# Layer-0 crosswise attention: scores run one step further ahead, and the max-row loads are tracked per head

A Trainium2 kernel in raw Bass, reviewed for correctness before it was run.

## The reference

~~~python
import numpy as np
import jax
import jax.numpy as jnp
def _softmax(x, axis=-1):
    return jax.nn.softmax(x, axis=axis)
def _gelu(x):
    return jax.nn.gelu(x, approximate=True)
def _silu(x):
    return jax.nn.silu(x)
def _sigmoid(x):
    return jax.nn.sigmoid(x)
def _layernorm(x, axis=-1, eps=1e-05):
    m = jnp.mean(x, axis=axis, keepdims=True)
    v = jnp.var(x, axis=axis, keepdims=True)
    return (x - m) / jnp.sqrt(v + eps)
def _scatter_add(tgt, idx, src, axis=0):
    return tgt.at[idx].add(src)
def _segment_sum(src, seg, n):
    return jax.ops.segment_sum(src, seg, n)
kernel_name = 'mk_flamingo_gated_d2_seqx_r8_46d15c'
def setup_inputs(seed: int=0):
    np.random.seed(seed)
    _w = jnp.asarray
    def _rec_inputs():
        import jax
        import jax.numpy as jnp
        _rk = jax.random.key(seed)
        x = 7.22e-05 + 1 * jax.random.normal(jax.random.fold_in(_rk, 1), (2, 256, 128), jnp.float32)
        _lenS = 256 - jax.random.randint(jax.random.fold_in(_rk, 7), (2,), 0, max(1, 256 // 4) + 1, jnp.int32)
        _lenS2 = 512 - jax.random.randint(jax.random.fold_in(_rk, 8), (2,), 0, max(1, 512 // 4) + 1, jnp.int32)
        _ctx_1024P = jax.random.normal(jax.random.fold_in(_rk, 11), (2, 16, 128), jnp.float32)
        _ctx_1024c = jax.random.dirichlet(jax.random.fold_in(_rk, 511), 0.3 * jnp.ones((16,), jnp.float32), (2, 512))
        _ctx_1024t = jnp.einsum('bsk,bkd->bsd', _ctx_1024c, _ctx_1024P)
        _ctx_1024t = _ctx_1024t * jax.lax.rsqrt(jnp.mean(jnp.square(_ctx_1024t)) + 1e-12) * 0.953939
        ctx_1024 = 4.13588e-05 + 0.999923 * (_ctx_1024t + 0.3 * jax.random.normal(jax.random.fold_in(_rk, 611), (2, 512, 128), jnp.float32))
        _validS = jnp.arange(256)[None, :] < _lenS[:, None]
        _validS2 = jnp.arange(512)[None, :] < _lenS2[:, None]
        _causal = jnp.tril(jnp.ones((256, 256), dtype=bool))
        mask_1x1xSxS2_bk0 = jnp.logical_not(jnp.broadcast_to(_validS2[0:1, None, None, :], (1, 1, 256, 512)))
        mask_BxSxS2_bk1 = jnp.broadcast_to(_validS2[:, None, :], (2, 256, 512))
        _g = jax.random.normal(jax.random.fold_in(_rk, 9001), (2, 2), jnp.float32)
        _g = jnp.sign(_g) * jnp.maximum(jnp.abs(_g), 1.0) + (_g == 0) * 1.0
        g_xattn = _g[0]
        g_ffn = _g[1]
        return (x, ctx_1024, mask_1x1xSxS2_bk0, mask_BxSxS2_bk1, g_xattn, g_ffn)
    x, ctx_1024, mask_1x1xSxS2_bk0, mask_BxSxS2_bk1, g_xattn, g_ffn = _rec_inputs()
    def _L0_xattn_setup():
        import jax, jax.numpy as jnp
        import numpy as np
        import math
        EMBED_DIM = 128
        NUM_HEADS = 16
        HEAD_DIM = EMBED_DIM // NUM_HEADS
        B, S = (4, 256)
        key = jax.random.key(seed)
        ks = jax.random.split(key, 7)
        std = math.sqrt(2.0 / EMBED_DIM)
        inp = {'query': jax.random.normal(ks[0], (B, S, EMBED_DIM), dtype=jnp.float32), 'key': jax.random.normal(ks[1], (B, S, EMBED_DIM), dtype=jnp.float32), 'value': jax.random.normal(ks[2], (B, S, EMBED_DIM), dtype=jnp.float32), 'Wq': jax.random.normal(ks[3], (EMBED_DIM, EMBED_DIM), dtype=jnp.float32) * std, 'bq': jnp.zeros((EMBED_DIM,), dtype=jnp.float32), 'Wk': jax.random.normal(ks[4], (EMBED_DIM, EMBED_DIM), dtype=jnp.float32) * std, 'bk': jnp.zeros((EMBED_DIM,), dtype=jnp.float32), 'Wv': jax.random.normal(ks[5], (EMBED_DIM, EMBED_DIM), dtype=jnp.float32) * std, 'bv': jnp.zeros((EMBED_DIM,), dtype=jnp.float32), 'Wo': jax.random.normal(ks[6], (EMBED_DIM, EMBED_DIM), dtype=jnp.float32) * std, 'bo': jnp.zeros((EMBED_DIM,), dtype=jnp.float32), 'mask': jnp.tril(jnp.ones((S, S), dtype=bool))[None, None, :, :]}
        return inp
    _L0_xattn_all = _L0_xattn_setup()
    _L0_xattn_in = {k: v for k, v in _L0_xattn_all.items() if k in ('Wq', 'bq', 'Wk', 'bk', 'Wv', 'bv', 'Wo', 'bo')}
    del _L0_xattn_all
    def _L0_ffn_setup():
        import jax, jax.numpy as jnp
        import numpy as np
        IN_FEATURES = 128
        ACT_BITS = 4
        def _hadamard(size: int) -> np.ndarray:
            h = np.array([[1.0]], dtype=np.float64)
            while h.shape[0] < size:
                h = np.block([[h, h], [h, -h]])
            return (h / np.sqrt(size)).astype(np.float32)
        def _quantize_activations(x, bits=ACT_BITS):
            pos = 2 ** (bits - 1) - 1
            neg = 2 ** (bits - 1)
            scale = jnp.clip(jnp.max(jnp.abs(jax.lax.stop_gradient(x)), axis=-1, keepdims=True), 1e-05) / pos
            q = jnp.clip(jnp.round(x / scale), -neg, pos) * scale
            return x + jax.lax.stop_gradient(q - x)
        def _ternary_quantize_ste(w):
            scale = jnp.clip(jnp.mean(jnp.abs(jax.lax.stop_gradient(w)), axis=1, keepdims=True), 1e-05)
            n = w / scale
            tern = jnp.where(n > 0.5, 1.0, jnp.where(n < -0.5, -1.0, 0.0))
            q = tern * scale
            return w + jax.lax.stop_gradient(q - w)
        key = jax.random.key(seed)
        k1, k2 = jax.random.split(key)
        x = jax.random.normal(k1, (8, 1024, IN_FEATURES), dtype=jnp.float32)
        bound = 1.0 / np.sqrt(IN_FEATURES)
        weight = jax.random.uniform(k2, (128, IN_FEATURES), dtype=jnp.float32, minval=-bound, maxval=bound)
        return {'x': x, 'weight': weight}
    _L0_ffn_all = _L0_ffn_setup()
    _L0_ffn_in = {k: v for k, v in _L0_ffn_all.items() if k in ('weight',)}
    del _L0_ffn_all
    def _L1_xattn_setup():
        import jax, jax.numpy as jnp
        import numpy as np
        D_MODEL = 128
        NUM_HEADS = 16
        D_K = 64
        D_V = 64
        B, L = (2, 256)
        key = jax.random.key(seed)
        ks = jax.random.split(key, 12)
        std_qk = np.sqrt(2.0 / (D_MODEL + D_K)).astype(np.float32)
        std_v = np.sqrt(2.0 / (D_MODEL + D_V)).astype(np.float32)
        return {'input_Q': jax.random.normal(ks[0], (B, L, D_MODEL), jnp.float32), 'input_K': jax.random.normal(ks[1], (B, L, D_MODEL), jnp.float32), 'input_V': jax.random.normal(ks[2], (B, L, D_MODEL), jnp.float32), 'attn_mask': jax.random.randint(ks[3], (B, L, L), 0, 2).astype(jnp.bool_), 'W_Q': std_qk * jax.random.normal(ks[4], (NUM_HEADS * D_K, D_MODEL), jnp.float32), 'b_Q': jnp.zeros((NUM_HEADS * D_K,), jnp.float32), 'W_K': std_qk * jax.random.normal(ks[5], (NUM_HEADS * D_K, D_MODEL), jnp.float32), 'b_K': jnp.zeros((NUM_HEADS * D_K,), jnp.float32), 'W_V': std_v * jax.random.normal(ks[6], (NUM_HEADS * D_V, D_MODEL), jnp.float32), 'b_V': jnp.zeros((NUM_HEADS * D_V,), jnp.float32), 'W_out': std_v * jax.random.normal(ks[7], (D_MODEL, NUM_HEADS * D_V), jnp.float32), 'b_out': jnp.zeros((D_MODEL,), jnp.float32)}
    _L1_xattn_all = _L1_xattn_setup()
    _L1_xattn_in = {k: v for k, v in _L1_xattn_all.items() if k in ('W_Q', 'b_Q', 'W_K', 'b_K', 'W_V', 'b_V', 'W_out', 'b_out')}
    del _L1_xattn_all
    def _L1_ffn_setup():
        import jax, jax.numpy as jnp
        import numpy as np
        TOP_K = 4
        CAP_FACTOR = 4
        def swiglu(x, w1, w2, w3):
            return jax.nn.silu(x @ w1) * (x @ w3) @ w2
        key = jax.random.key(seed)
        ks = jax.random.split(key, 8)
        B, S, D, H, E = (2, 256, 128, 64, 32)
        Hs = 2 * H
        sd = lambda *sh: 1.0 / np.sqrt(sh[-2])
        x = jax.random.normal(ks[0], (B, S, D), dtype=jnp.float32)
        Wg = jax.random.normal(ks[1], (D, E), dtype=jnp.float32) * (1.0 / np.sqrt(D))
        W1 = jax.random.normal(ks[2], (E, D, H), dtype=jnp.float32) * (1.0 / np.sqrt(D))
        W3 = jax.random.normal(ks[3], (E, D, H), dtype=jnp.float32) * (1.0 / np.sqrt(D))
        W2 = jax.random.normal(ks[4], (E, H, D), dtype=jnp.float32) * (1.0 / np.sqrt(H))
        Ws1 = jax.random.normal(ks[5], (D, Hs), dtype=jnp.float32) * (1.0 / np.sqrt(D))
        Ws3 = jax.random.normal(ks[6], (D, Hs), dtype=jnp.float32) * (1.0 / np.sqrt(D))
        Ws2 = jax.random.normal(ks[7], (Hs, D), dtype=jnp.float32) * (1.0 / np.sqrt(Hs))
        return {'x': x, 'Wg': Wg, 'W1': W1, 'W2': W2, 'W3': W3, 'Ws1': Ws1, 'Ws2': Ws2, 'Ws3': Ws3}
    _L1_ffn_all = _L1_ffn_setup()
    _L1_ffn_in = {k: v for k, v in _L1_ffn_all.items() if k in ('Wg', 'W1', 'W2', 'W3', 'Ws1', 'Ws2', 'Ws3')}
    del _L1_ffn_all
    return {'x': x, 'ctx_1024': ctx_1024, 'mask_1x1xSxS2_bk0': mask_1x1xSxS2_bk0, 'mask_BxSxS2_bk1': mask_BxSxS2_bk1, 'g_xattn': g_xattn, 'g_ffn': g_ffn, 'L0_xattn_Wq': _L0_xattn_in['Wq'], 'L0_xattn_bq': _L0_xattn_in['bq'], 'L0_xattn_Wk': _L0_xattn_in['Wk'], 'L0_xattn_bk': _L0_xattn_in['bk'], 'L0_xattn_Wv': _L0_xattn_in['Wv'], 'L0_xattn_bv': _L0_xattn_in['bv'], 'L0_xattn_Wo': _L0_xattn_in['Wo'], 'L0_xattn_bo': _L0_xattn_in['bo'], 'L0_ffn_weight': _L0_ffn_in['weight'], 'L1_xattn_W_Q': _L1_xattn_in['W_Q'], 'L1_xattn_b_Q': _L1_xattn_in['b_Q'], 'L1_xattn_W_K': _L1_xattn_in['W_K'], 'L1_xattn_b_K': _L1_xattn_in['b_K'], 'L1_xattn_W_V': _L1_xattn_in['W_V'], 'L1_xattn_b_V': _L1_xattn_in['b_V'], 'L1_xattn_W_out': _L1_xattn_in['W_out'], 'L1_xattn_b_out': _L1_xattn_in['b_out'], 'L1_ffn_Wg': _L1_ffn_in['Wg'], 'L1_ffn_W1': _L1_ffn_in['W1'], 'L1_ffn_W2': _L1_ffn_in['W2'], 'L1_ffn_W3': _L1_ffn_in['W3'], 'L1_ffn_Ws1': _L1_ffn_in['Ws1'], 'L1_ffn_Ws2': _L1_ffn_in['Ws2'], 'L1_ffn_Ws3': _L1_ffn_in['Ws3']}
def reference(x, ctx_1024, mask_1x1xSxS2_bk0, mask_BxSxS2_bk1, g_xattn, g_ffn, L0_xattn_Wq, L0_xattn_bq, L0_xattn_Wk, L0_xattn_bk, L0_xattn_Wv, L0_xattn_bv, L0_xattn_Wo, L0_xattn_bo, L0_ffn_weight, L1_xattn_W_Q, L1_xattn_b_Q, L1_xattn_W_K, L1_xattn_b_K, L1_xattn_W_V, L1_xattn_b_V, L1_xattn_W_out, L1_xattn_b_out, L1_ffn_Wg, L1_ffn_W1, L1_ffn_W2, L1_ffn_W3, L1_ffn_Ws1, L1_ffn_Ws2, L1_ffn_Ws3):
    import jax
    import jax.numpy as jnp
    def _L0_xattn_ref(query, key, value, Wq, bq, Wk, bk, Wv, bv, Wo, bo, mask):
        import jax, jax.numpy as jnp
        import numpy as np
        import math
        EMBED_DIM = 128
        NUM_HEADS = 16
        HEAD_DIM = EMBED_DIM // NUM_HEADS
        B, S = (4, 256)
        Bt, St, E = query.shape
        H, D = (NUM_HEADS, HEAD_DIM)
        q = (query @ Wq.T + bq).reshape(Bt, St, H, D).transpose(0, 2, 1, 3)
        k = (key @ Wk.T + bk).reshape(Bt, -1, H, D).transpose(0, 2, 1, 3)
        v = (value @ Wv.T + bv).reshape(Bt, -1, H, D).transpose(0, 2, 1, 3)
        scores = jnp.einsum('bhqd,bhkd->bhqk', q, k) / math.sqrt(D)
        neg_inf = jnp.asarray(jnp.finfo(scores.dtype).min, scores.dtype)
        scores = jnp.where(mask, scores, neg_inf)
        attention = jax.nn.softmax(scores, axis=-1)
        out = jnp.einsum('bhqk,bhkd->bhqd', attention, v)
        out = out.transpose(0, 2, 1, 3).reshape(Bt, St, E)
        return out @ Wo.T + bo
    def _L0_ffn_ref(x, weight):
        import jax, jax.numpy as jnp
        import numpy as np
        IN_FEATURES = 128
        ACT_BITS = 4
        def _hadamard(size: int) -> np.ndarray:
            h = np.array([[1.0]], dtype=np.float64)
            while h.shape[0] < size:
                h = np.block([[h, h], [h, -h]])
            return (h / np.sqrt(size)).astype(np.float32)
        def _quantize_activations(x, bits=ACT_BITS):
            pos = 2 ** (bits - 1) - 1
            neg = 2 ** (bits - 1)
            scale = jnp.clip(jnp.max(jnp.abs(jax.lax.stop_gradient(x)), axis=-1, keepdims=True), 1e-05) / pos
            q = jnp.clip(jnp.round(x / scale), -neg, pos) * scale
            return x + jax.lax.stop_gradient(q - x)
        def _ternary_quantize_ste(w):
            scale = jnp.clip(jnp.mean(jnp.abs(jax.lax.stop_gradient(w)), axis=1, keepdims=True), 1e-05)
            n = w / scale
            tern = jnp.where(n > 0.5, 1.0, jnp.where(n < -0.5, -1.0, 0.0))
            q = tern * scale
            return w + jax.lax.stop_gradient(q - w)
        H = jnp.asarray(_hadamard(IN_FEATURES))
        xh = x @ H
        xq = _quantize_activations(xh)
        wq = _ternary_quantize_ste(weight)
        return jnp.einsum('bsi,oi->bso', xq, wq)
    def _L1_xattn_ref(input_Q, input_K, input_V, attn_mask, W_Q, b_Q, W_K, b_K, W_V, b_V, W_out, b_out):
        import jax, jax.numpy as jnp
        import numpy as np
        D_MODEL = 128
        NUM_HEADS = 16
        D_K = 64
        D_V = 64
        B, L = (2, 256)
        batch = input_Q.shape[0]
        Q = (input_Q @ W_Q.T + b_Q).reshape(batch, -1, NUM_HEADS, D_K).transpose(0, 2, 1, 3)
        K = (input_K @ W_K.T + b_K).reshape(batch, -1, NUM_HEADS, D_K).transpose(0, 2, 1, 3)
        V = (input_V @ W_V.T + b_V).reshape(batch, -1, NUM_HEADS, D_V).transpose(0, 2, 1, 3)
        scores = jnp.einsum('bhqd,bhkd->bhqk', Q, K) / np.sqrt(D_K).astype(np.float32)
        scores = jnp.where(attn_mask[:, None, :, :], jnp.float32(-10000.0), scores)
        attn = jax.nn.softmax(scores, axis=-1)
        out = jnp.einsum('bhqk,bhkd->bhqd', attn, V)
        out = out.transpose(0, 2, 1, 3).reshape(batch, -1, NUM_HEADS * D_V)
        return out @ W_out.T + b_out
    def _L1_ffn_ref(x, Wg, W1, W2, W3, Ws1, Ws2, Ws3):
        import jax, jax.numpy as jnp
        import numpy as np
        TOP_K = 4
        CAP_FACTOR = 4
        def swiglu(x, w1, w2, w3):
            return jax.nn.silu(x @ w1) * (x @ w3) @ w2
        B, S, D = x.shape
        E = Wg.shape[1]
        T = B * S
        xf = x.reshape(T, D)
        scores = jax.nn.softmax(xf @ Wg, axis=-1)
        weights, indices = jax.lax.top_k(scores, TOP_K)
        P = T * TOP_K
        pair_expert = indices.reshape(-1)
        pair_token = jnp.repeat(jnp.arange(T), TOP_K)
        pair_weight = weights.reshape(-1).astype(xf.dtype)
        C = CAP_FACTOR * P // E
        y = jnp.zeros_like(xf)
        for e in range(E):
            pos = jnp.nonzero(pair_expert == e, size=C, fill_value=P)[0]
            valid = pos < P
            safe = jnp.minimum(pos, P - 1)
            tok = jnp.where(valid, pair_token[safe], 0)
            w = jnp.where(valid, pair_weight[safe], 0.0)
            xg = xf[tok]
            out = swiglu(xg, W1[e], W2[e], W3[e]) * w[:, None]
            y = y.at[tok].add(out)
        z = swiglu(xf, Ws1, Ws2, Ws3)
        return (y + z).reshape(B, S, D)
    x = x + jnp.tanh(g_xattn[0]) * _L0_xattn_ref(_layernorm(x, axis=-1), ctx_1024, ctx_1024, L0_xattn_Wq, L0_xattn_bq, L0_xattn_Wk, L0_xattn_bk, L0_xattn_Wv, L0_xattn_bv, L0_xattn_Wo, L0_xattn_bo, mask_1x1xSxS2_bk0)
    x = x + jnp.tanh(g_ffn[0]) * _L0_ffn_ref(_layernorm(x, axis=-1), L0_ffn_weight)
    x = x + jnp.tanh(g_xattn[1]) * _L1_xattn_ref(_layernorm(x, axis=-1), ctx_1024, ctx_1024, mask_BxSxS2_bk1, L1_xattn_W_Q, L1_xattn_b_Q, L1_xattn_W_K, L1_xattn_b_K, L1_xattn_W_V, L1_xattn_b_V, L1_xattn_W_out, L1_xattn_b_out)
    x = x + jnp.tanh(g_ffn[1]) * _L1_ffn_ref(_layernorm(x, axis=-1), L1_ffn_Wg, L1_ffn_W1, L1_ffn_W2, L1_ffn_W3, L1_ffn_Ws1, L1_ffn_Ws2, L1_ffn_Ws3)
    return x
_drawn_inputs = setup_inputs
def setup_inputs(seed=0):
    import zlib
    import numpy as np
    out = dict(_drawn_inputs(seed))
    spreads = {'g_ffn': (-1.0, 0.6),
     'L0_xattn_bq': (0.0, 0.1),
     'L0_xattn_bk': (0.0, 0.8),
     'L0_xattn_bv': (0.0, 0.1),
     'L0_xattn_bo': (0.0, 0.1),
     'L1_xattn_b_Q': (0.0, 0.1),
     'L1_xattn_b_K': (0.0, 0.8),
     'L1_xattn_b_V': (0.0, 0.1),
     'L1_xattn_b_out': (0.0, 0.1)}
    factors = {}
    for name, (base, spread) in spreads.items():
        noise = np.random.default_rng([zlib.crc32(name.encode()), seed]).standard_normal(out[name].shape)
        drawn = base * np.exp(spread * noise) if base else spread * noise
        out[name] = jnp.asarray(drawn.astype(out[name].dtype))
    for name, factor in factors.items():
        out[name] = (out[name] * factor).astype(out[name].dtype)
    return out
~~~

## The kernel before

This version passed the check below.

Parts that the change does not touch are left out, as marked.

~~~python
import concourse.bass as bass
from concourse import mybir
from contextlib import ExitStack
F32 = mybir.dt.float32
F32R = mybir.dt.float32r
BF16 = mybir.dt.bfloat16
U8 = mybir.dt.uint8
ALU = mybir.AluOpType
ACT = mybir.ActivationFunctionType
X = mybir.AxisListType.X
P = 128
B, SQ, SK = 2, 256, 512
TOK = B * SQ
NT = TOK // P
NC = B * SK // P
NQ = SQ // P
NK = SK // P
LN_EPS = 1e-5
COL, NCOLS = {}, 0
for _name, _n in (("bq0", 1), ("bk0", 1), ("bq00", 1), ("bk00", 1), ("bq1", 8), ("bk1", 8), ("gates", 4), ("lo_k", 1), ("lo_q", 1),
                  ("neg_half", 4), ("bv0", 1), ("bv1", 8)):
    COL[_name], NCOLS = slice(NCOLS, NCOLS + _n), NCOLS + _n
FAR = 1.7e38
EXPERTS, HID, TOP = 32, 64, 4
CAP = 4 * TOK * TOP // EXPERTS
PAIRS = EXPERTS // 2
HALVES = PAIRS + 1
LEAD = 6
NS, NP, NCOL = 3, 6, 8
NV = 4
NV1 = 3
NKQ = 3
class Block:
    def __init__(self, m, layer, b, g, first):
        self.m, self.layer, self.b, self.g, self.first = m, layer, b, g, first
        self.heads, self.width, self.depth = ((4, 32, 8), (2, 64, 64))[layer]
        self.groups = (4, 8)[layer]
        self.units = self.heads * NQ
        self.end = first + self.units
        last = layer == 1 and b == B - 1 and g == self.groups - 1
        self.mix_at = self.end + (1 if last or (layer == 0 and g == 3) else (2, 3)[layer])
        self.copy_at = self.mix_at + (2 if layer == 1 and not last else 1)
        self.unmix_at, self.remix_at = self.copy_at + 1, self.copy_at + 3
        self.out_at = self.copy_at + (1 if layer else 5)
def make_blocks():
    blocks, first = [], 0
    for layer in range(2):
        for b in range(B):
            for g in range((4, 8)[layer]):
                blocks.append(Block(len(blocks), layer, b, g, first))
                first = blocks[-1].end
    return blocks
BLOCKS = make_blocks()
TOTAL = BLOCKS[-1].end
L1_AT = BLOCKS[8].first
EXPERTS_AT = TOTAL - 1
QUADS = PAIRS // 2
STEPS = QUADS + 1
LN01_AT = 0
Y_DONE = {(k.layer, k.b): k.out_at + 1 for k in BLOCKS if k.g == k.groups - 1}
LATE_JOBS = {"ln": 7, "logits": 8, "rank": 13, "turn_gate": 15}
LATE_ROUTER = {4: (0, 1), 6: (3,), 9: (6,), 10: (8, 9, 10), 13: (12,)}
HIDDEN_AT = {e: (e,) for e in range(2 * STEPS)}
HIDDEN_AT.update({STEPS: (), STEPS + 1: (STEPS,), STEPS + 2: (STEPS + 1,), STEPS + 3: (STEPS + 2, STEPS + 3)})
CROSS_AT = BLOCKS[1].first
CROSS_LEAD = 14
def crosswise(u):
    return CROSS_AT <= u < L1_AT
def scores_at(u):
    return max(u - CROSS_LEAD, 1 + (u - CROSS_AT) // 2) if crosswise(u) else u - LEAD
S_ORDER = sorted(range(TOTAL), key=lambda u: (scores_at(u), crosswise(u), u))
S_NUMBER = {u: n for n, u in enumerate(S_ORDER)}
S_AT = {t: [u for u in S_ORDER if scores_at(u) == t] for t in range(-LEAD, TOTAL)}
GATHERS = {scores_at(k.end - 1) + 1: k for k in BLOCKS[1:8]}
def scored_block(k):
    return 1 + max(S_NUMBER[u] for u in range(k.first, k.end))
def turned_before(u):
    return u if u < CROSS_AT else u - L1_AT + CROSS_AT
def probs_slot(u):
    return u % (NP - 1) if u < L1_AT else (u - L1_AT) % NP
def make_plan():
    before = [("k", 0), ("kn", 0), ("ln", 0, 0), ("q", 0), ("qn", 0)]
    plan = {1: [("v0", 0)]}
    for k in BLOCKS[8:]:
        plan.setdefault(k.first - (13 if k.g or k.b else 15), []).append(("k", k.m))
        plan.setdefault(k.first - 11, []).append(("q", k.m))
    for o, name in ((3, "kn"), (6, "qn"), (8, "v0")):
        plan.setdefault(LN01_AT + o, []).append((name, 1))
    for two in range(8):
        for half in range(2):
            plan.setdefault(BLOCKS[8 + 2 * two].first - 4 + 4 * half, []).append(("v1", two, half))
    plan.setdefault(18, []).append(("turn_fw",))
    plan.setdefault(LN01_AT + 4, []).append(("ln", 0, 1))
    for k in (BLOCKS[3], BLOCKS[7]):
        plan.setdefault(k.unmix_at, []).append(("unmix", k.b))
        plan.setdefault(k.remix_at, []).append(("remix", k.b))
    for b in range(B):
        for o, job in ((1, ("turn_x", b)), (3, ("rotate", b)), (7, ("turn_xq", b)), (9, ("ffn", b)),
                       (12, ("ln", 2, b))):
            plan.setdefault(Y_DONE[0, b] + o, []).append(job)
    after = {}
    for o, name in ((4, "ln"), (6, "logits"), (11, "rank"), (13, "turn_gate")):
        for b in range(B):
            job = (name, 3, b) if name == "ln" else (name, b)
            if b:
                after.setdefault(LATE_JOBS[name], []).append(job)
            else:
                plan.setdefault(Y_DONE[1, b] + o, []).append(job)
    order = before + [j for t in sorted(plan) for j in plan[t]] + [j for o in sorted(after) for j in after[o]]
    number = {j: n for n, j in enumerate(order)}
    last = [j for o in after for j in after[o]]
    place, count = {}, [0, 0]
    for j in order:
        i = 1 if j in last else number[j] % 2
        place[j] = (i, count[i])
        count[i] += 1
    highs, count = {}, 0
    for j in order:
        if j[0] in ("k", "q", "kn", "qn"):
# ... lines 120 to 122 left out
BEFORE, PLAN, AFTER, NUMBER, PLACE, HIGHS = make_plan()
MORE_ON_ACT = (68, 70, 78, 80, 102, 110, 112)
GATE_SLOTS = 4
RING = 3
LAG = 3
WEIGHTS_AT = dict(zip((88, 90, 92, 94, 96, 98, 106, 107, 109, 110, 112, 113, 115, 116, 118, 119, 122, 123, 124, 125, 126, 127), range(22)))
WEIGHTS_LATER = {0: (22,), 1: (23, 24), 2: (25, 26)}
def on_act(u):
    return u % 2 == 1 or u in MORE_ON_ACT
SPLIT_AT = dict(zip((22, 32, 42, 49, 54, 58, 62, 66, 70, 74, 77, 80),
                    [("ctx", 0), ("ctx", 1)] + [("w1", g) for g in range(8)] + [("ctx", 2), ("ctx", 3)]))
EXPERT_PIECES = (slice(0, 6), slice(6, 12), slice(12, HALVES))
PIECES_FROM = 14
VALUES_AT = {4: (0, (0, 1, 2, 3)), 20: (1, (0,)), 22: (1, (1,)), 29: (1, (2,)), 37: (1, (3,))}
# ... lines 137 to 142 left out
def unit(u):
    k = [k for k in BLOCKS if k.first <= u < k.end][0]
    return (k, *divmod(u - k.first, NQ))
def build(nc, a, out):
    ctx = ExitStack()
    with ctx:
        def sb(name, shape, dt=F32):
            return ctx.enter_context(nc.sbuf_tensor(name, shape, dt))
        def sem(name):
            return ctx.enter_context(nc.semaphore(name))
        bank = [ctx.enter_context(nc.psum_tensor(f"bank{i}", [P, 512], F32)) for i in range(8)]
# ... lines 154 to 245 left out
        sel_b = fs[:, 1, 32:96].bitcast(BF16).rearrange("p (t e) -> p t e", t=NT)
        ex, sc, above, equal, run, sel, kept = (small[:, 64 * i:64 * i + 64].rearrange("p (t e) -> p t e", t=NQ) for i in range(7))
        wgt = small[:, 4 * P - 64:4 * P].rearrange("p (t e) -> p t e", t=NQ)
        ones32 = fs[:, 1, P - EXPERTS:P]
        ones_b, before_b = (bo0[:, c:c + P // 2].bitcast(BF16) for c in (0, P // 2))
        early = w1_early[:, :, :, :, :].rearrange("p g n i c -> p (g n i c)")
        def w1_part(n, g):
            return (w1_early if g < 4 else w1_late)[:, g % 4, n, :, :]
        def w1_values(n, g):
            return (w1_early if g < 4 else w1_late)[:, g % 4:g % 4 + 2, n, 2, :]
        flat = probsT[:, :, :, :, :].rearrange("p a h k q -> p (a h k q)")
        silu = flat[:, 2048:3072].rearrange("p (i t) -> p i t", i=2)
        hidT = masked
        gate_rows = [flat[:, c + 2 * SQ * i:c + 2 * SQ * (i + 1)] for c in (3072, 7168) for i in range(2)]
        q1_flat = q1[:, :, :, :, :].rearrange("p s h n q -> p (s h n q)")
        hid_high, hid_low = (q1_flat[:, 6 * SQ * i:6 * SQ * (i + 1)].rearrange("p (i t) -> p i t", i=RING) for i in range(2))
        yT = tmp[:, :, :].rearrange("p t c -> p (t c)")
        low_flat = k1_low[:, :, :].rearrange("p i k -> p (i k)")
        query_flat = q1_split[:, :, :, :].rearrange("p i n q -> p (i n q)")
        ctx_flat = ctx_parts[:, :, :].rearrange("p n c -> p (n c)")
        homes = [t[:, c:c + 512] for t, begin, end in ((parts, 3072, 6144), (early, 0, 3072), (low_flat, 0, 1024), (query_flat, 0, 1024),
                                                       (parts, 0, 3072), (ctx_flat, 0, 2048)) for c in range(begin, end, 512)]
        def expert_step(low, which, d):
            if d < QUADS:
                return homes[3 * d + which][:, 256 * low:256 * low + 256]
            c = 256 * (which % 2) + 128 * low
            return homes[3 * d + which // 2][:, c:c + 128]
        def expert_part(low, which, p):
            d, i = divmod(p, 2)
            return expert_step(low, which, d)[:, i * P:(i + 1) * P]
        ld = {n: sem("ld_" + n) for n in (
            "x0", "x1", "ctx0", "ctx1", "cols", "ident", "had", "w00", "w0", "w0v", "bo0", "m0", "m0T", "rows", "w1", "bo1", "m1", "fw", "wg", "moe0", "moe1", "moe2")}
        late_ready = sem("late_ready")
        warm_ready = sem("warm_ready")
        mask_ready = [sem("mask0_ready"), sem("mask1_ready")]
        maskT_ready = sem("maskT_ready")
        ident_ready = sem("ident_ready")
        tanh_ready = sem("tanh_ready")
        fw_ready = sem("fw_ready")
        dve_step = sem("dve_step")
        var_ready = sem("var_ready")
        rstd_ready = sem("rstd_ready")
        minus_ready = sem("minus_ready")
        xn_ready = sem("xn_ready")
        xn_by_pool = sem("xn_by_pool")
        scored = sem("scored")
        maxed = sem("maxed")
        exped = sem("exped")
        recipped = sem("recipped")
        normed = sem("normed")
        turned = sem("turned")
        gathered = sem("gathered")
        rows_staged = sem("rows_staged")
        rows_loaded = sem("rows_loaded")
        crossed = sem("crossed")
        cross_exped = sem("cross_exped")
        copied = [sem("copied0"), sem("copied1")]
        mixed = sem("mixed")
        mix_copied = sem("mix_copied")
        mix_half = sem("mix_half")
        projected_out = sem("projected_out")
        job_done = sem("job_done")
        job_free = [sem("job_free0"), sem("job_free1")]
        half_done = sem("half_done")
        high_ready = sem("high_ready")
        split_step = sem("split_step")
        ctx_split = sem("ctx_split")
        k_staged = [sem("k_staged0"), sem("k_staged1")]
        q_staged = [sem("q_staged0"), sem("q_staged1")]
        stacked0 = [sem(f"stacked0_{i}") for i in range(4)]
        val_ready = sem("val_ready")
        w1_split = sem("w1_split")
        x1_high_ready = sem("x1_high_ready")
        k_stacked = [sem(f"k_stacked{i}") for i in range(NKQ)]
        q_stacked = [sem(f"q_stacked{i}") for i in range(NKQ)]
        q0_ready = sem("q0_ready")
        y_used = sem("y_used")
        bias_scaled = sem("bias_scaled")
        biased = sem("biased")
        xq_ready = sem("xq_ready")
        lmax_ready = sem("lmax_ready")
        sel_ready = sem("sel_ready")
        wgt_ready = sem("wgt_ready")
        gate_staged = sem("gate_staged")
        gate_loaded = [sem(f"gate_loaded{i}") for i in range(GATE_SLOTS)]
        u_ready = sem("u_ready")
        v_ready = sem("v_ready")
        silu_ready = sem("silu_ready")
        prod_ready = sem("prod_ready")
        hid_ready = sem("hid_ready")
        high_hid_ready = sem("high_hid_ready")
        low_hid_ready = sem("low_hid_ready")
        last_low_ready = sem("last_low_ready")
        weights_split = sem("weights_split")
        yT_ready = sem("yT_ready")
        y_turned = sem("y_turned")
        down_done = sem("down_done")
        stored = sem("stored")
        BY_DVE, BY_POOL = ((0, 0), (3, 1)), ((0, 1), (2, 0), (2, 1), (3, 0))
        LN = {(0, 0): 0, (0, 1): 1, (1, 0): 2, (2, 0): 3, (1, 1): 4, (2, 1): 5, (3, 0): 6, (3, 1): 7}
        def ln_tiles(n, b):
            return range(NQ * b, NQ * b + NQ)
        def normed_rows(n, b):
            return (xn_ready, NQ * (BY_DVE.index((n, b)) + 1)) if (n, b) in BY_DVE else (xn_by_pool, NQ * (BY_POOL.index((n, b)) + 1))
        def gated(e):
            return e + 1 - (e + 1) // STEPS
        def jobs_done(groups):
            return 1 + max(n for j, n in NUMBER.items() if (j[0] in ("k", "q") and j[1] - 16 in groups)
                           or (j[0] == "v1" and 2 * j[1] - 8 in groups))
        def freed(job):
            return job_free[PLACE[job][0]], PLACE[job][1] + 1
        staged_k = nc.dram_tensor("staged_k", (B, P, 4, SK), F32R, kind="Internal").ap()
        staged_gate = nc.dram_tensor("staged_gate", (B, PAIRS, 2, SQ), F32, kind="Internal").ap()
        staged_q = nc.dram_tensor("staged_q", (B, P, 4, SQ), F32R, kind="Internal").ap()
        staged_rows = nc.dram_tensor("staged_rows", (2, P, 32), F32, kind="Internal").ap()
        block = ctx.enter_context(nc.Block())
        @block.sync
        def _(sp):
            sp.dma_start(x_sb[:, 0:NQ, :], a["x"][:, 0:NQ, :]).then_inc(ld["x0"], 16)
            sp.dma_start(ctxT[:, 0:SK], a["ctxT"][:, 0:SK]).then_inc(ld["ctx0"], 16)
            sp.dma_start(w0T[:, 0:2, :], a["w0T"][:, 0:2, :]).then_inc(ld["w0"], 16)
            sp.dma_start(fw[:, :], a["L0_ffn_weight"]).then_inc(ld["fw"], 16)
            sp.dma_start(m0_u8[:, :, :], a["mask0"]).then_inc(ld["m0"], 16)
            sp.dma_start(m0T_u8[:, :, :], a["mask0T"]).then_inc(ld["m0T"], 16)
            sp.dma_start(w0T[:, 2:4, :], a["w0T"][:, 2:4, :]).then_inc(ld["w0v"], 16)
            sp.dma_start(x_sb[:, NQ:NT, :], a["x"][:, NQ:NT, :]).then_inc(ld["x1"], 16)
            sp.dma_start(ctxT[:, SK:2 * SK], a["ctxT"][:, SK:2 * SK]).then_inc(ld["ctx1"], 16)
            sp.dma_start(bo0[:, :], a["L0_xattn_bo"].partition_broadcast(P)).then_inc(ld["bo0"], 16)
            sp.dma_start(had[:, :], a["hadamard"]).then_inc(ld["had"], 16)
            def stage_k0(b):
                sp.wait_ge(*freed(("kn", b)))
                sp.dma_start(staged_k[b, :, 0:3:2, :].bitcast(F32),
                             k1_high[:, b, :].bitcast(F32).unsqueeze(1).to_broadcast([P, 2, SK])).then_inc(k_staged[b], 16)
                sp.dma_start(staged_k[b, :, 1, :].bitcast(F32), k1_low[:, b, :].bitcast(F32)).then_inc(k_staged[b], 16)
            def stage_q0(b):
                sp.wait_ge(*freed(("qn", b)))
                sp.dma_start(staged_q[b, :, 0:2, :].bitcast(F32),
                             q1_split[:, b, 0, :].bitcast(F32).unsqueeze(1).to_broadcast([P, 2, SQ])).then_inc(q_staged[b], 16)
                sp.dma_start(staged_q[b, :, 2, :].bitcast(F32), q1_split[:, b, 1, :].bitcast(F32)).then_inc(q_staged[b], 16)
            def stage_rows(k):
                n = k.m - 1
                sp.wait_ge(gathered, n + 1)
                sp.dma_start(staged_rows[k.m % 2], rows_turned[:, :]).then_inc(rows_staged, 16)
                sp.wait_ge(rows_staged, 16 * (n + 1))
                src = staged_rows[k.m % 2].rearrange("(i l h t) c -> l h t i c", i=4, l=4, t=NQ)
                for low in range(2):
                    for h in range(4):
                        p = 32 * h + 4 * low + 3
                        sp.dma_start(q0[p:p + 1, k.m % 4, h, :].bitcast(F32).rearrange("p (t i c) -> p t i c", t=NQ, i=4),
                                     src[low, h:h + 1]).then_inc(rows_loaded, 16)
            def stack_k0(k):
                i, c = k.m % 4, 32 * k.g
                sp.wait_ge(k_staged[k.b], 32)
                if k.m == 4:
                    sp.wait_ge(scored, scored_block(BLOCKS[0]))
                elif k.m > 4:
                    sp.wait_ge(crossed, BLOCKS[k.m - 4].end - CROSS_AT)
                sp.dma_start(k0[:, i, :].bitcast(F32),
                             staged_k[k.b, c:c + 32, :, :].bitcast(F32).rearrange("c j k -> (c j) k")).then_inc(stacked0[i], 16)
            def stack_q0(k):
                i, c = k.m % 4, 32 * k.g
                sp.wait_ge(q_staged[k.b], 32)
                if k.m == 4:
                    sp.wait_ge(scored, scored_block(BLOCKS[0]))
                elif k.m > 4:
                    sp.wait_ge(crossed, BLOCKS[k.m - 4].end - CROSS_AT)
                for h in range(4):
                    sp.dma_start(q0[32 * h:32 * h + 32, i, h, :].bitcast(F32),
                                 staged_q[k.b, c + 8 * h:c + 8 * h + 8, :, :].bitcast(F32)
                                 .rearrange("c j q -> (c j) q")).then_inc(stacked0[i], 16)
            sp.wait_ge(late_ready, 4)
            sp.dma_start(staged_k[:, :, 3, :].bitcast(F32).rearrange("b p k -> p b k"),
                         ones_row.unsqueeze(1).to_broadcast([P, B, SK])).then_inc(ld["rows"], 16)
            sp.dma_start(staged_q[:, :, 3, :].bitcast(F32).rearrange("b p q -> p b q"),
                         zero_row.unsqueeze(1).to_broadcast([P, B, SQ])).then_inc(ld["rows"], 16)
            stage_k0(0)
            stage_q0(0)
            sp.wait_ge(late_ready, 5)
            sp.wait_ge(ld["rows"], 32)
            for k in BLOCKS[1:4]:
                stack_k0(k)
                stack_q0(k)
            sp.dma_start(m1_u8[:, :, :, :], a["mask1"]).then_inc(ld["m1"], 16)
            sp.dma_start(w1_flat[:, :], a["w1"]).then_inc(ld["w1"], 16)
            sp.dma_start(w1_out[:, :, :], a["w1_out"]).then_inc(ld["bo1"], 16)
            sp.dma_start(bo1[:, :], a["L1_xattn_b_out"].partition_broadcast(P)).then_inc(ld["bo1"], 16)
            sp.dma_start(wg[:, :], a["L1_ffn_Wg"]).then_inc(ld["wg"], 16)
            stage_k0(1)
            stage_rows(BLOCKS[1])
            stage_q0(1)
            stage_rows(BLOCKS[2])
            for k in BLOCKS[4:8]:
                stack_k0(k)
                stack_q0(k)
                if k.m >= 5:
                    stage_rows(BLOCKS[k.m - 2])
            stage_rows(BLOCKS[6])
            stage_rows(BLOCKS[7])
            own = [slice(64 * h, 64 * h + 64) for h in range(2)]
            def stack_k(k):
                i, s = k.m % 2, k.m % NKQ
                sp.wait_ge(*freed(("k", k.m)))
                sp.wait_ge(scored, scored_block(BLOCKS[k.m - NKQ]))
# ... lines 449 to 495 left out
        def _(pool):
# ... lines 497 to 515 left out
            splits = [0]
            def split(high, low, full, ready):
                splits[0] += 1
                pool.tensor_scalar(high, full, 1.0, 1.0, ALU.mult, ALU.mult).then_inc(split_step, 1)
                pool.wait_ge(split_step, splits[0])
                pool.tensor_tensor(low, full, high.bitcast(F32), ALU.subtract).then_inc(ready, 1)
            def split_part(what, n):
                if what == "ctx":
# ... lines 524 to 639 left out
        def _(act):
# ... lines 641 to 662 left out
            def exp_crossed(u):
                k, h, half = unit(u)
                act.wait_ge(crossed, u - CROSS_AT + 1)
                if k.m >= 2:
                    act.wait_ge(mixed, k.m - 1)
                act.activation(probsT[:, k.m % 2, h, 2 * half:2 * half + 2, :],
                               turn_bank[u % 2][:, :].rearrange("p (k q) -> p k q", q=SQ),
                               ACT.Exp, scale=float(k.depth) ** -0.5).then_inc(cross_exped, 1)
# ... lines 671 to 796 left out
        def _(dve):
# ... lines 798 to 826 left out
            def mask_max(u):
# ... lines 828 to 830 left out
                if crosswise(u):
                    c = u - k.first
                    if n >= 2:
                        dve.wait_ge(maxed, n - 1)
# ... lines 835 to 845 left out
            def gather(k):
                n = k.m - 1
                high, low = row_parts[:, 0:8], row_parts[:, 8:16]
                dve.wait_ge(maxed, scored_block(k))
                step(dve.tensor_copy(high, nm[:, k.m % 2, :]))
                step(dve.tensor_tensor(low, nm[:, k.m % 2, :], high.bitcast(F32), ALU.subtract))
                if n:
                    dve.wait_ge(rows_staged, 16 * n)
# ... lines 854 to 867 left out
            def job(j):
# ... lines 869 to 884 left out
                elif name in ("kn", "qn"):
                    dve.wait_ge(high_ready, HIGHS[j])
                    if name == "kn":
                        low, bank_in, bias, high = k1_low[:, j[1], :], job_bank[:, :], bk0, k1_high[:, j[1], :]
                    else:
                        low, bank_in, bias, high = q1_split[:, j[1], 1, :], job_bank[:, 0:SQ], bq0, q1_split[:, j[1], 0, :]
                    dve.scalar_tensor_tensor(out=low, in0=bank_in, scalar=bias[:, 0:1], in1=high.bitcast(F32),
                                             op0=ALU.add, op1=ALU.subtract).then_inc(free, 1)
                elif name == "v1":
                    two, half = j[1:]
                    dve.wait_ge(job_done, n + 1)
                    if two >= 1:
                        dve.wait_ge(mixed, 8 if two < NV1 else 8 + 2 * (two - NV1 + 1))
                    dve.tensor_copy(val1[:, two % NV1, 2 * half:2 * half + 2, :],
                                    job_bank[:, :].rearrange("p (k c) -> p k c", k=2)).then_inc(free, 1)
                elif name == "ln" and j[1] >= 2:
# ... lines 901 to 903 left out
                elif name in ("k", "q"):
# ... lines 905 to 919 left out
                    if name == "k":
                        if k.m < 10:
                            dve.wait_ge(k_staged[k.m - 8], 32)
                        else:
                            dve.wait_ge(k_stacked[(k.m - 2) % NKQ], 64 * turns_of_stack(k.m - 2))
                        low, bank_in, bias, high = k1_low[:, i, :], job_bank[:, :], bk1, k1_high[:, k.m % NKQ, :]
                    else:
                        if k.m < 10:
                            dve.wait_ge(q_staged[k.m - 8], 32)
                        else:
                            dve.wait_ge(q_stacked[(k.m - 2) % NKQ], 64 * turns_of_stack(k.m - 2))
                        low, bank_in, bias, high = q1_split[:, i, 1, :], job_bank[:, 0:SQ], bq1, q1_split[:, i, 0, :]
                    dve.scalar_tensor_tensor(out=low, in0=bank_in, scalar=bias[:, row], in1=high.bitcast(F32),
                                             op0=ALU.add, op1=ALU.subtract).then_inc(free, 1)
            def quantise(b, part):
# ... lines 935 to 1112 left out
        def _(pe):
            def turn_tiles(dst, tiles, rows=P):
                for t, src in enumerate(tiles):
                    ins = pe.transpose(dst[0:rows, t * P:t * P + P], src, ident[:, :])
                return ins
            def three(dst, high, low, moving_high, moving_low):
                pe.matmul(dst, high, moving_high, start=True, stop=False)
                pe.matmul(dst, high, moving_low, start=False, stop=False)
                return pe.matmul(dst, low, moving_high, start=False, stop=True)
            def job(j):
                name, (i, before) = j[0], PLACE[j]
# ... lines 1124 to 1126 left out
                if name in ("k", "q"):
                    k = BLOCKS[j[1]]
                    if k.layer == 1:
                        pe.wait_ge(w1_split, k.g + 1)
                        high, low = (w1_part(n, k.g)[:, 0 if name == "q" else 1, :] for n in range(2))
                        if name == "q":
                            pe.wait_ge(*freed(("ln", 2, k.b)))
                            c = slice(k.b * SQ, k.b * SQ + SQ)
                            ins = three(job_bank[:, 0:SQ], high, low, x1_high[:, c], x1_low[:, c])
                        else:
                            pe.wait_ge(ctx_split, 2 * k.b + 2)
                            c = slice(k.b * SK, k.b * SK + SK)
                            ins = three(job_bank[:, :], high, low, ctx_high[:, c], ctx_low[:, c])
                        ins.then_inc(job_done, 1)
                        return
# ... lines 1142 to 1160 left out
                elif name == "v1":
                    two, half = j[1:]
                    b, g = divmod(2 * two, 8)
                    pe.wait_ge(w1_split, g + 2)
                    pe.wait_ge(ctx_split, 2 * b + 2)
                    for i in range(2):
                        c = (b * NK + 2 * half + i) * P
                        ins = three(job_bank[:, i * SQ:(i + 1) * SQ], ctx_high[:, c:c + P], ctx_low[:, c:c + P],
                                    w1_values(0, g), w1_values(1, g))
# ... lines 1170 to 1201 left out
                    pe.wait_ge(ld["wg"], 16)
                    pe.wait_ge(*freed(("ln", 3, j[1])))
                    for t in range(NQ):
                        c = j[1] * SQ + t * P
                        ins = pe.matmul(job_bank[:, t * EXPERTS:(t + 1) * EXPERTS], xnT[:, 0, c:c + P], wg[:, :],
                                        start=True, stop=True)
                elif name == "rank":
                    pe.wait_ge(sel_ready, j[1] + 1)
                    for i in range(NQ):
                        t = j[1] * NQ + i
                        for s in range(t + 1):
                            ins = pe.matmul(job_bank[:, i * EXPERTS:(i + 1) * EXPERTS],
                                            (before_b if s == t else ones_b)[:, :], sel_b[:, s, :],
                                            start=(s == 0), stop=(s == t))
                else:
                    pe.wait_ge(wgt_ready, j[1] + 1)
                    ins = turn_tiles(job_bank, [wgt[:, t, :] for t in range(NQ)], rows=EXPERTS)
                ins.then_inc(job_done, 1)
            def scores(u):
                k, h, qt = unit(u)
                n = S_NUMBER[u]
                dst = score_bank[n % 2][:, :]
                i, q = k.m % 2, slice(qt * P, qt * P + P)
                if n >= 2:
                    pe.wait_ge(maxed, n - 1)
                if k.layer == 0:
                    if k.m == 0:
                        pe.wait_ge(*freed(("k", 0)))
                        if h < 3:
                            pe.wait_ge(q0_ready, h + 1)
                        else:
                            pe.wait_ge(*freed(("q", 0)))
                    else:
                        pe.wait_ge(stacked0[k.m % 4], 80 * turns_of_stack0(k.m))
                    pe.matmul(dst, q0[:, k.m % 4, h, q], k0[:, k.m % 4, :], start=True, stop=True).then_inc(scored, 1)
                else:
                    pe.wait_ge(late_ready, 10)
                    s = k.m % NKQ
                    pe.wait_ge(k_stacked[s], 64 * turns_of_stack(k.m))
                    pe.wait_ge(q_stacked[s], 64 * turns_of_stack(k.m))
                    pe.matmul(dst, q1_high[:, s, h, q], k1_high[:, s, :], start=True, stop=False)
                    pe.matmul(dst, q1_both[:, s, h, q], k1_both[:, s, h, :], start=False, stop=True).then_inc(scored, 1)
            def turn(u):
                o = turned_before(u)
                pe.wait_ge(*((exped, u + 1) if u < L1_AT else (normed, u - L1_AT + 1)))
                if o >= 2:
                    pe.wait_ge(copied[u % 2], o // 2)
                if u in (L1_AT, L1_AT + 1):
                    pe.wait_ge(cross_exped, u - 1 - CROSS_AT)
                turn_tiles(turn_bank[u % 2], [probs[:, probs_slot(u), i * P:i * P + P] for i in range(NK)]).then_inc(turned, 1)
            def cross(u):
                k, h, half = unit(u)
                dst = turn_bank[u % 2]
                if u == k.first:
                    pe.wait_ge(rows_loaded, 128 * k.m)
                if u < CROSS_AT + 2:
                    pe.wait_ge(maskT_ready, 1)
                    pe.wait_ge(ident_ready, 1)
                    pe.wait_ge(copied[u % 2], CROSS_AT // 2)
                else:
                    pe.wait_ge(cross_exped, u - CROSS_AT - 1)
                pe.matmul(dst[:, :], ident_b[:, :], maskT[:, 2 * half:2 * half + 2, :], start=True, stop=True, skip_group_check=True)
                for n in range(2):
                    c = (2 * half + n) * P
                    ins = pe.matmul(dst[:, n * SQ:n * SQ + SQ], k0[:, k.m % 4, c:c + P], q0[:, k.m % 4, h, :],
                                    start=False, stop=True, skip_group_check=True)
                ins.then_inc(crossed, 1)
            def mix(k):
                if crosswise(k.first):
                    pe.wait_ge(cross_exped, k.end - CROSS_AT)
                else:
                    for i in range(2):
                        pe.wait_ge(copied[i], turned_before(k.end - 1) // 2 + 1)
                if k.layer == 0:
                    pe.wait_ge(val_ready, k.m + 1)
                    v = val[:, k.g, :, :]
                    first, last = k.g % 2 == 0, k.g % 2 == 1
                else:
                    two, odd = divmod(k.m - 8, 2)
                    for half in range(2):
                        pe.wait_ge(*freed(("v1", two, half)))
                    v = val1[:, two % NV1, :, odd * P:odd * P + P]
                    first = last = True
                if k.m and (k.layer or k.g == 0):
                    pe.wait_ge(mix_copied, mixes(k) - 1)
                w, c = k.width, 0 if k.layer else SQ * (k.g // 2)
                for i in range(NK):
                    for h in range(k.heads):
                        ins = pe.matmul(mix_bank[w * h:w * h + w, c:c + SQ], v[:, i, w * h:w * h + w],
                                        probsT[:, k.m % 2, h, i, :], start=(first and i == 0), stop=(last and i == NK - 1))
                ins.then_inc(mixed, 1)
            def project_out(k):
                n = mixes(k)
                pe.wait_ge(*((mix_copied, n) if k.layer else freed(("remix", k.b))))
                if k.layer == 1 and k.g == 0:
                    pe.wait_ge(ld["bo1"], 32)
                if (k.layer == 0 or k.g == 0) and (k.layer or k.b):
                    pe.wait_ge(y_used, 2 * k.layer + k.b)
                for t in range(NQ):
                    c = k.b * SQ + t * P
                    ins = pe.matmul(y_bank[:, c:c + P], mixT[:, n % 2, t * P:t * P + P],
                                    w1_out[:, k.g, :] if k.layer else w0T[:, 3, :],
                                    start=((k.layer == 0 or k.g == 0) and t == 0),
                                    stop=(k.g == k.groups - 1), skip_group_check=True)
                ins.then_inc(projected_out, 1)
            def keep_busy(n):
                for _ in range(n):
                    pe.matmul(mix_bank[:, 0:SQ], val[:, 0, 0, :], val[:, 0, 0:2, :], start=True, stop=True)
# ... lines 1310 to 1345 left out
            def down(e):
# ... lines 1347 to 1356 left out
                for i, p in enumerate(range(2 * d, min(2 * d + 2, HALVES))):
                    high, low = (hid[:, e % RING, i * SQ:(i + 1) * SQ] for hid in (hid_high, hid_low))
                    w_high, w_low = expert_part(0, 2, p), expert_part(1, 2, p)
                    pe.matmul(y, w_high, high, start=(p == 0), stop=False, skip_group_check=True)
                    pe.matmul(y, w_low, high, start=False, stop=False, skip_group_check=True)
                    ins = pe.matmul(y, w_high, low, start=False, stop=(p == PAIRS), skip_group_check=True)
                ins.then_inc(down_done, 1)
            def turn_y(b):
# ... lines 1365 to 1448 left out
def kernel(**inputs):
# ... lines 1450 to 1455 left out
    def give(name, array):
        arrays[f"in_{name}"] = array
        args[name] = nc.dram_tensor(f"in_{name}", array.shape, _mybir.dt.from_np(array.dtype), kind="ExternalInput").ap()
    for name, array in lay_out(inputs, _np).items():
        give(name, _np.ascontiguousarray(array))
    out = nc.dram_tensor("out_0", (2, 256, 128), _mybir.dt.float32, kind="ExternalOutput").ap()
# ... lines 1462 to 1465 left out
~~~

## The change

The change scores crosswise units 15 steps ahead of their crossing instead of 14, so the row maxima are gathered earlier and their trip through DRAM has more time to finish. The loads of the max rows into `q0` are issued head by head, each head with its own semaphore. PE then waits only for the two rows of the head it is about to cross, instead of all eight rows at the start of a block.

~~~diff
--- before.py
+++ after.py
@@ -62,9 +62,9 @@
 LATE_ROUTER = {4: (0, 1), 6: (3,), 9: (6,), 10: (8, 9, 10), 13: (12,)}
 HIDDEN_AT = {e: (e,) for e in range(2 * STEPS)}
 HIDDEN_AT.update({STEPS: (), STEPS + 1: (STEPS,), STEPS + 2: (STEPS + 1,), STEPS + 3: (STEPS + 2, STEPS + 3)})
 CROSS_AT = BLOCKS[1].first
-CROSS_LEAD = 14
+CROSS_LEAD = 15
 def crosswise(u):
     return CROSS_AT <= u < L1_AT
 def scores_at(u):
     return max(u - CROSS_LEAD, 1 + (u - CROSS_AT) // 2) if crosswise(u) else u - LEAD
@@ -295,9 +295,9 @@
         normed = sem("normed")
         turned = sem("turned")
         gathered = sem("gathered")
         rows_staged = sem("rows_staged")
-        rows_loaded = sem("rows_loaded")
+        rows_loaded = [sem(f"rows_loaded{h}") for h in range(4)]
         crossed = sem("crossed")
         cross_exped = sem("cross_exped")
         copied = [sem("copied0"), sem("copied1")]
         mixed = sem("mixed")
@@ -387,13 +387,13 @@
                 sp.wait_ge(gathered, n + 1)
                 sp.dma_start(staged_rows[k.m % 2], rows_turned[:, :]).then_inc(rows_staged, 16)
                 sp.wait_ge(rows_staged, 16 * (n + 1))
                 src = staged_rows[k.m % 2].rearrange("(i l h t) c -> l h t i c", i=4, l=4, t=NQ)
-                for low in range(2):
-                    for h in range(4):
+                for h in range(4):
+                    for low in range(2):
                         p = 32 * h + 4 * low + 3
                         sp.dma_start(q0[p:p + 1, k.m % 4, h, :].bitcast(F32).rearrange("p (t i c) -> p t i c", t=NQ, i=4),
-                                     src[low, h:h + 1]).then_inc(rows_loaded, 16)
+                                     src[low, h:h + 1]).then_inc(rows_loaded[h], 16)
             def stack_k0(k):
                 i, c = k.m % 4, 32 * k.g
                 sp.wait_ge(k_staged[k.b], 32)
                 if k.m == 4:
@@ -1251,10 +1251,10 @@
                 turn_tiles(turn_bank[u % 2], [probs[:, probs_slot(u), i * P:i * P + P] for i in range(NK)]).then_inc(turned, 1)
             def cross(u):
                 k, h, half = unit(u)
                 dst = turn_bank[u % 2]
-                if u == k.first:
-                    pe.wait_ge(rows_loaded, 128 * k.m)
+                if half == 0:
+                    pe.wait_ge(rows_loaded[h], 32 * k.m)
                 if u < CROSS_AT + 2:
                     pe.wait_ge(maskT_ready, 1)
                     pe.wait_ge(ident_ready, 1)
                     pe.wait_ge(copied[u % 2], CROSS_AT // 2)
~~~

## The check

The check is the build for the chip, then a run in the instruction-level simulator with its race detector on. The run must end, and the outputs must be finite and agree with the reference within bounds. The ways it can end:

A. it passes
B. a data race: two accesses to the same memory (SBUF, PSUM or DRAM) that nothing orders, a PSUM bank conflict among them
C. a semaphore race: a wait that different increments can meet, or an increment or clear that is not ordered with a wait and can change what the wait sees
D. deadlock or hang: instructions wait on each other for ever, whether the build finds the cycle, the simulator stops, or the run times out
E. NaN or inf turns up in an output or on the way
F. wrong values: finite, but they differ from the reference by more than the check allows
G. a read of memory that was never written or still holds another tile's data, or an access out of bounds
H. the build refuses the kernel: no space, an operand or instruction that the hardware rules do not allow, or a check of the builder such as low-precision accumulation
I. the chip stops the program with an error

## The review, before the run

**Schedule.** `CROSS_AT` is 8, `L1_AT` is 64, and a layer-0 block has 8 units. From unit 23 on, scores run at step u-15. `GATHERS` moves to steps 5, 9, 17, 25, 33, 41, 49 (before: 5, 10, 18, 26, 34, 42, 50), with no key collisions.

**Score inputs, `k0`/`q0` slots (m % 4).** Block 5 is first scored at step 25, and its stack waits for crossed >= 8 (step 15). Block 6 is scored at 33 after crossed >= 16 (step 23). Block 7 is scored at 41 after crossed >= 24 (step 31). The `stacked0` waits of 80 per turn are unchanged. Safe.

**Deadlock.** Gather n+1 waits for `rows_staged` 16*n. On SP, `stage_rows(BLOCKS[3])` sits behind `stack_k0(5)`, which needs step 15, and it is needed by the gather at 25. `stage_rows(BLOCKS[4])` sits behind stack 6 (step 23) and is needed at 33. `stage_rows(BLOCKS[5])` sits behind stack 7 (step 31) and is needed at 41. No cycle.

**`nm` (m % 2).** From block 2 on, gather k runs at k.end-15 (block 1's at 5); the score behind the first overwrite, from block k+2, comes at k.end-7. Safe.

**`staged_rows[m % 2]`.** Block m+2 overwrites it after gathered m+2. That follows scores PE issues at step m.first+8, after the head-3 wait at m.first+6. Safe.

**Row addressing and counts.** `p = 32 * h + 4 * low + 3` and `src[low, h:h + 1]` are unchanged; only the loops swap. Each head gets two DMAs of 16 per block, so `32 * k.m` is the right total. `half == 0` covers each head once, and half 1 follows in PE order.

**`rows_loaded[h]`, the least trusted place.** The total is right only if block m+1's increments cannot arrive before block m's have all arrived, for example because PE has passed its wait for block m first. SP never waits on `rows_loaded`. The only path that holds back `stage_rows` for m+1 is `sp.wait_ge(gathered, n + 1)`, from a gather that waits for the last score of block m+1.

Before the change, that last score was at PE step (m+1).end-1-14 = m.first+1. PE had then already passed the single wait `128 * k.m` at `cross(m.first)`. Every row load of block m was known to have landed before any load of block m+1 was issued, so one counter was enough.

Now the last score is at step m.first. The waits sit at `cross` of m.first, m.first+2, m.first+4 and m.first+6 for heads 0 to 3. For block 3 (first = 24), unit 39 is scored at step 24 and gather 4 runs at DVE step 25. PE waits for `rows_loaded[1]` >= 96 at step 26, `[2]` at 28 and `[3]` at 30. SP may issue block 4's row loads, which increment the same three semaphores, while those waits are pending. Head 0 is exposed too if the step issues its scores before its cross.

The other SP waits do not close this. Between `stage_rows(BLOCKS[3])` and `stage_rows(BLOCKS[4])` stands crossed >= 16, which covers blocks 1 and 2 only. Between rows 1 and rows 2 stands only `stage_q0(1)`. Between rows 5, 6 and 7 nothing else stands.

So `rows_loaded[3]` can reach 96 with one of block 3's loads missing and one of block 4's counted. The Trainium skill's "DMA: Bandwidth & Descriptors" states that completion is not FIFO per issuing engine, and that a cumulative wait shared by DMAs in flight can pass before the earlier one has landed. The rest of the kernel respects this: `stacked0`, `k_stacked`, `q_stacked` and `gate_loaded` all have one semaphore per slot. The new list is split by head but not by block.

In simulated time block 3's rows probably land first, because block 4's still need a store, a wait and a load. Values would then be right, but a detector that follows ordering should object.

**Numerics and build.** No arithmetic, shape or dtype changes. Three more semaphores are unlikely to exceed the supply.

Chances: A 0.13, B 0.08, C 0.73, D 0.03, E 0.005, F 0.01, G 0.005, H 0.005, I 0.005.

Forecast: C.

## The result

The version failed with a semaphore race.

~~~text
SemaphoreRace: SP (I-120) increments semaphore 144:rows_loaded0 from 32 to 48 and is not ordered after PE (I-3261)'s wait for it >= 32, which can be met by SP (I-106) (incremented it to 16), SP (I-107) (incremented it to 32) and also by SP (I-107) (incremented it to 32) and this update: on hardware the wait may pass after either.
~~~

## The repair

A later version passed the same check. Against the failing version:

~~~diff
--- before.py
+++ after.py
@@ -290,19 +290,19 @@
         xn_by_pool = sem("xn_by_pool")
         scored = sem("scored")
         maxed = sem("maxed")
         exped = sem("exped")
         recipped = sem("recipped")
         normed = sem("normed")
         turned = sem("turned")
         gathered = sem("gathered")
         rows_staged = sem("rows_staged")
-        rows_loaded = [sem(f"rows_loaded{h}") for h in range(4)]
+        rows_loaded = [[sem(f"rows_loaded{i}{h}") for h in range(4)] for i in range(2)]
         crossed = sem("crossed")
         cross_exped = sem("cross_exped")
         copied = [sem("copied0"), sem("copied1")]
         mixed = sem("mixed")
         mix_copied = sem("mix_copied")
         mix_half = sem("mix_half")
         projected_out = sem("projected_out")
         job_done = sem("job_done")
         job_free = [sem("job_free0"), sem("job_free1")]
@@ -381,24 +381,26 @@
                 sp.wait_ge(*freed(("qn", b)))
                 sp.dma_start(staged_q[b, :, 0:2, :].bitcast(F32),
                              q1_split[:, b, 0, :].bitcast(F32).unsqueeze(1).to_broadcast([P, 2, SQ])).then_inc(q_staged[b], 16)
                 sp.dma_start(staged_q[b, :, 2, :].bitcast(F32), q1_split[:, b, 1, :].bitcast(F32)).then_inc(q_staged[b], 16)
             def stage_rows(k):
                 n = k.m - 1
                 sp.wait_ge(gathered, n + 1)
                 sp.dma_start(staged_rows[k.m % 2], rows_turned[:, :]).then_inc(rows_staged, 16)
                 sp.wait_ge(rows_staged, 16 * (n + 1))
+                if k.m >= 3:
+                    sp.wait_ge(crossed, BLOCKS[k.m - 2].end - 1 - CROSS_AT)
                 src = staged_rows[k.m % 2].rearrange("(i l h t) c -> l h t i c", i=4, l=4, t=NQ)
                 for h in range(4):
                     for low in range(2):
                         p = 32 * h + 4 * low + 3
                         sp.dma_start(q0[p:p + 1, k.m % 4, h, :].bitcast(F32).rearrange("p (t i c) -> p t i c", t=NQ, i=4),
-                                     src[low, h:h + 1]).then_inc(rows_loaded[h], 16)
+                                     src[low, h:h + 1]).then_inc(rows_loaded[k.m % 2][h], 16)
             def stack_k0(k):
                 i, c = k.m % 4, 32 * k.g
                 sp.wait_ge(k_staged[k.b], 32)
                 if k.m == 4:
                     sp.wait_ge(scored, scored_block(BLOCKS[0]))
                 elif k.m > 4:
                     sp.wait_ge(crossed, BLOCKS[k.m - 4].end - CROSS_AT)
                 sp.dma_start(k0[:, i, :].bitcast(F32),
                              staged_k[k.b, c:c + 32, :, :].bitcast(F32).rearrange("c j k -> (c j) k")).then_inc(stacked0[i], 16)
@@ -1247,19 +1249,19 @@
                 if o >= 2:
                     pe.wait_ge(copied[u % 2], o // 2)
                 if u in (L1_AT, L1_AT + 1):
                     pe.wait_ge(cross_exped, u - 1 - CROSS_AT)
                 turn_tiles(turn_bank[u % 2], [probs[:, probs_slot(u), i * P:i * P + P] for i in range(NK)]).then_inc(turned, 1)
             def cross(u):
                 k, h, half = unit(u)
                 dst = turn_bank[u % 2]
                 if half == 0:
-                    pe.wait_ge(rows_loaded[h], 32 * k.m)
+                    pe.wait_ge(rows_loaded[k.m % 2][h], 32 * ((k.m + 1) // 2))
                 if u < CROSS_AT + 2:
                     pe.wait_ge(maskT_ready, 1)
                     pe.wait_ge(ident_ready, 1)
                     pe.wait_ge(copied[u % 2], CROSS_AT // 2)
                 else:
                     pe.wait_ge(cross_exped, u - CROSS_AT - 1)
                 pe.matmul(dst[:, :], ident_b[:, :], maskT[:, 2 * half:2 * half + 2, :], start=True, stop=True, skip_group_check=True)
                 for n in range(2):
                     c = (2 * half + n) * P
~~~

## Which parts matter

Each of these was run through the same check:

- only the part of the repair at lines 390 to 390 (from `src = staged_rows[k.m % 2].rearrange("(i l h t) c -> l h t i c", i=4, `) of the failing version: failed with a semaphore race, as before
- the repair without its part at lines 390 to 390 (from `src = staged_rows[k.m % 2].rearrange("(i l h t) c -> l h t i c", i=4, `) of the failing version: passed the check

## Why

**The fault.** `rows_loaded[h]` is one cumulative semaphore per head, shared by all the layer-0 blocks from 1 to 7. Each block adds two loads of 16, through `.then_inc(rows_loaded[h], 16)`, and PE waits with `pe.wait_ge(rows_loaded[h], 32 * k.m)`. Such a wait is sound only if block m+1 cannot add to the semaphore before block m's increments of it have all arrived, as they have once PE has rightly passed the wait for block m. Before it issues block m+1's loads, SP waits neither on `rows_loaded[h]` nor for PE to have passed that wait.

**Reading the message.** Only head 0's loads touch `rows_loaded0`, two per block. I-106 and I-107 take it to 16 and 32, so they are block 1's `low` 0 and 1. The third increment, from 32 to 48, is block 2's `low` 0.

The instruction numbers agree, if each wait is one instruction. Block 1's eight loads are I-106 to I-113. `stage_q0(1)` takes I-114 to I-116. The `gathered` wait, the store and the `rows_staged` wait of `stage_rows(BLOCKS[2])` take I-117 to I-119. I-120 is then block 2's first load. A wait for 32 means `k.m` is 1, so I-3261 stands at the head of `cross(8)`.

**Why the two are unordered.** I-120 follows `sp.wait_ge(gathered, n + 1)`. That gather follows `dve.wait_ge(maxed, scored_block(k))`, and so the scores of unit 23, the last of block 2.

- With `CROSS_LEAD` 14, unit 23 was scored at step max(9, 8) = 9, after `cross(8)`. The single wait there was passed before block 2's rows could be issued.
- With 15, unit 23 is scored at step max(8, 8) = 8, the step of `cross(8)` itself. PE's step loop is left out, but the message implies that the scores come first there.

The wait can therefore be met by I-106 and I-107, or by I-107 and I-120 with I-106 still missing.

Moving the wait into each head widens the gap. Heads 1 to 3 of block 1 wait at steps 10, 12 and 14, later than the scoring of unit 23 even at the old lead. By this count the new waits alone, or the new lead alone, would already break the order (not run).

**The repair.** The part at line 390 is the added `sp.wait_ge(crossed, BLOCKS[k.m - 2].end - 1 - CROSS_AT)`. Alone it failed as before: it starts at `k.m >= 3` and never holds back block 2. Without it the rest passed, so it is not needed.

What removes the fault is the split `rows_loaded[k.m % 2][h]` together with the wait `32 * ((k.m + 1) // 2)`. The waits are 32 for blocks 1 and 2, 64 for 3 and 4, 96 for 5 and 6, and 128 for 7. Block 2 now adds to another semaphore than block 1.

The next block on the same semaphore is m+2, whose last score is at step m.first+8. Head 3 of block m waits at m.first+6. PE's program order, then `maxed` and `gathered`, put block m+2's loads after all of block m's waits.

This is a cure and does not merely silence the check. The `crossed` wait states an order that the gather already gives: for block 3 it asks for 7 crossings, units 8 to 14.

**Not settled.** No run shows a load of block 2 landing before one of block 1. The message also does not show which other heads or blocks would have been reported.

## On a chip

For the pair reported, harm is unlikely.

## The review in hindsight

The forecast was right, and so was the cause. The deciding step was to ask what holds back `stage_rows` for block m+1, to find only `sp.wait_ge(gathered, n + 1)`, and to compare the step of that block's last score with the steps of PE's waits: m.first+1 before the change, m.first after it.

The worked example used blocks 3 and 4 and heads 1 to 3. The first report came from blocks 1 and 2 at head 0, the case left conditional in "Head 0 is exposed too if the step issues its scores before its cross". The line that decides that condition is among those left out.

The review did not say that, by its own numbers, the per-head waits alone would lose the order even at the old lead.

Its remark that `staged_rows[m % 2]` is safe rests on the count that later explains why two semaphores per head suffice: scores at m.first+8 against the head-3 wait at m.first+6.

## What to carry to other kernels

A cumulative semaphore raised by DMAs, whose completions are not ordered with one another, is sound only while something orders the next round's increments after this round's have all arrived, for example after the waiter has passed this round's wait; correct totals do not show that. When a producer is moved earlier, or one wait is split into several later ones, find the last event that holds back the next round and compare its place with every wait in the consumer's program order. If the next round can overtake, alternate between two semaphores with counts per semaphore, then prove that the round after next cannot overtake.
